# A change to a kernel

A Trainium2 kernel in Tile for eight cores. Each change is traced through the code before it is run; then its result is given, and at the end why.

## The inputs

From the reference program:

~~~python
kernel_name = 'mk_flamingo_gated_d2_seqx_r4_683667'
~~~

The reference program's inputs, by name, type and shape, before any split over the cores:

~~~text
x: bfloat16 [8, 256, 256]
ctx_1024: bfloat16 [8, 256, 256]
g_xattn: bfloat16 [2]
g_ffn: bfloat16 [2]
L0_ffn_gate_w: bfloat16 [32, 256]
L0_ffn_gate_bias: bfloat16 [32]
L0_ffn_w_gate: bfloat16 [32, 128, 256]
L0_ffn_w_up: bfloat16 [32, 128, 256]
L0_ffn_w_down: bfloat16 [32, 256, 128]
L0_ffn_sh_gate: bfloat16 [256, 256]
L0_ffn_sh_up: bfloat16 [256, 256]
L0_ffn_sh_down: bfloat16 [256, 256]
L1_xattn_Wq: bfloat16 [256, 256]
L1_xattn_bq: bfloat16 [256]
L1_xattn_Wk: bfloat16 [256, 256]
L1_xattn_bk: bfloat16 [256]
L1_xattn_Wv: bfloat16 [256, 256]
L1_xattn_bv: bfloat16 [256]
L1_xattn_Wo: bfloat16 [256, 256]
L1_xattn_bo: bfloat16 [256]
L1_ffn_gate_w: bfloat16 [2, 256]
L1_ffn_w1: bfloat16 [2, 256, 1024]
L1_ffn_b1: bfloat16 [2, 1024]
L1_ffn_w2: bfloat16 [2, 1024, 256]
L1_ffn_b2: bfloat16 [2, 256]
L1_ffn_sw1: bfloat16 [256, 1024]
L1_ffn_sb1: bfloat16 [1024]
L1_ffn_sw2: bfloat16 [1024, 256]
L1_ffn_sb2: bfloat16 [256]
~~~

## The kernel

This version passes the check below. Parts that the changes do not touch are left out, as marked.

~~~python
import numpy as np
import ml_dtypes
from concourse import mybir, bass
BF = mybir.dt.bfloat16
F32 = mybir.dt.float32
ACTF = mybir.ActivationFunctionType
ALU = mybir.AluOpType
AX = mybir.AxisListType
NEG = -1.0e30
I32 = mybir.dt.int32
RSQ_MAGIC = float(0x5F3759DF - (1 << 22))
GROUPS = [list(range(8))]
# ... lines 13 to 21 left out
def _constants():
    i = np.arange(128)
    ident = np.eye(128)
# ... lines 25 to 28 left out
    t0h, t1h = b(t0), b(t1)
    t0l, t1l = b(t0 - t0h.astype(np.float64)), b(t1 - t1h.astype(np.float64))
# ... lines 31 to 43 left out
def kernel(tc, ins, outs):
    ET = mybir.EngineType
    with tc.manual_schedule(engines={ET.PE, ET.Activation, ET.DVE, ET.SP}):
        _body(tc, ins, outs)
def _body(tc, ins, outs):
    nc = tc.nc
    V, S, P, T, D = nc.vector, nc.scalar, nc.gpsimd, nc.tensor, nc.sync
    out = outs[0]
    cst_np, offs = _constants()
    cst_d = nc.inline_tensor(cst_np, name="cst")
    with (
        tc.sbuf_pool(name="keep", bufs=1) as kp,
# ... lines 56 to 63 stand in the diff
        def abank(dt=F32, name="a"):
            return pa.tile([128, 512 if dt == F32 else 1024], dt, name=name, tag="a")
        def obank(dt=F32, name="o"):
            return po.tile([128, 512 if dt == F32 else 1024], dt, name=name, tag="o")
        def K(shape, dt, name):
            return kp.tile(shape, dt, name=name)
        def cp(eng, o, i):
            if eng is S:
                S.copy(o, i)
            else:
                eng.tensor_copy(o, i)
        def mm(o, l, r, start, stop):
            T.matmul(o, l, r, start=start, stop=stop, skip_group_check=True)
        x_sb = K([128, 2, 256], BF, "x_sb")
        c_sb = K([128, 2, 256], BF, "c_sb")
# ... lines 79 to 86 stand in the diff
        gts = K([128, 4], F32, "gts")
        graw = K([128, 4], BF, "graw")
        P.dma_start(out=graw[:, 0:2], in_=ins["g_xattn"][:].partition_broadcast(128))
        P.dma_start(out=graw[:, 2:4], in_=ins["g_ffn"][:].partition_broadcast(128))
        gbias = K([128, 32], BF, "gbias")
        P.dma_start(out=gbias[:], in_=ins["L0_ffn_gate_bias"][:].partition_broadcast(128))
        D.dma_start(out=gw[:], in_=ins["L0_ffn_gate_w"][:, :])
        weg = K([128, 4, 256], BF, "weg")
        weu = K([128, 4, 256], BF, "weu")
        wed = K([128, 4, 256], BF, "wed")
        D.dma_start(out=weg[:], in_=ins["L0_ffn_w_gate"].rearrange("e i h -> i e h"))
        D.dma_start(out=weu[:], in_=ins["L0_ffn_w_up"].rearrange("e i h -> i e h"))
        D.dma_start(out=wed[:], in_=ins["L0_ffn_w_down"].rearrange("e (p a) i -> p e (a i)", a=2))
        shg = K([128, 2, 256], BF, "shg")
        shu = K([128, 2, 256], BF, "shu")
        shd = K([128, 2, 256], BF, "shd")
        wk = K([128, 2, 256], BF, "wk")
        wv = K([128, 2, 256], BF, "wv")
        wq = K([128, 2, 256], BF, "wq")
        wo = K([128, 2, 256], BF, "wo")
# ... lines 107 to 109 left out
        brow = K([8, 4, 32], BF, "brow")
        P.memset(brow[:].rearrange("r j d -> r (j d)"), 0.0)
        D.dma_start(out=brow[0:4, :, 0:16], in_=ins["L1_xattn_bq"].rearrange("(s j d) -> s j d", s=4, j=4))
        D.dma_start(out=brow[4:8, :, 0:16], in_=ins["L1_xattn_bk"].rearrange("(s j d) -> s j d", s=4, j=4))
        bvo = K([1, 2, 256], BF, "bvo")
        D.dma_start(out=bvo[0:1, 0, :], in_=ins["L1_xattn_bv"][:].unsqueeze(0))
        D.dma_start(out=bvo[0:1, 1, :], in_=ins["L1_xattn_bo"][:].unsqueeze(0))
        D.dma_start(out=cst[:, nT:], in_=cst_d[:, nT:])
        gw1b = K([128, 2, 256], BF, "gw1b")
        D.dma_start(out=gw1b[:].rearrange("p a f -> p (a f)"), in_=ins["L1_ffn_gate_w"].rearrange("a f -> (a f)").partition_broadcast(128))
        ones = K([128, 512], BF, "ones")
        V.memset(ones[:], 1.0)
        identf = K([128, 128], F32, "identf")
        wkT = K([128, 2, 4, 4, 32], BF, "wkT")
        wqT = K([128, 2, 4, 4, 32], BF, "wqT")
        vv = K([128, 2, 16, 17], BF, "vv")
        mpad = K([128, 2, 4, 128], BF, "mpad")
        P.tensor_copy(identf[:], ident)
        P.memset(wkT[:].rearrange("p c s j d -> p (c s j d)"), 0.0)
        P.memset(wqT[:].rearrange("p c s j d -> p (c s j d)"), 0.0)
        P.memset(vv[:].rearrange("p a h d -> p (a h d)"), 1.0)
        P.memset(mpad[:].rearrange("p a s c -> p (a s c)"), 0.0)
        w1 = K([128, 3, 2, 1024], BF, "w1")
# ... lines 133 to 176 stand in the diff
        csq = K([128, 2, 256], F32, "csq")
        chi = K([128, 2, 256], BF, "chi")
# ... lines 179 to 214 stand in the diff
            T.transpose(ps[:, c * 32:(c + 1) * 32], gw[:, c * 128:(c + 1) * 128], ident[:32, :32])
        S.copy(gwT[:].rearrange("p c e -> p (c e)"), ps[:, 0:64])
        shgT = K([128, 2, 256], BF, "shgT")
        shuT = K([128, 2, 256], BF, "shuT")
        shdT = K([128, 2, 256], BF, "shdT")
        wvT = K([128, 2, 256], BF, "wvT")
        woT = K([128, 2, 256], BF, "woT")
        wegT = K([128, 4, 2, 128], BF, "wegT")
        weuT = K([128, 4, 2, 128], BF, "weuT")
        wedT = K([128, 4, 256], BF, "wedT")
        def e_t(src, dst, e2, eng, bk):
# ... lines 226 to 230 left out
        def d_t(e2, eng, bk):
            ps = bk(BF, name="wtp")
            for ee in range(2):
                for a in range(2):
                    T.transpose(ps[:, (ee * 2 + a) * 128:(ee * 2 + a + 1) * 128], wed[:, e2 * 2 + ee, a * 128:(a + 1) * 128], ident)
            for ee in range(2):
                cp(eng, wedT[:, e2 * 2 + ee, :].rearrange("i (p a) -> i a p", a=2), ps[:, ee * 256:(ee + 1) * 256].rearrange("i (a p) -> i a p", a=2))
        def sq_t(src, dst, eng, bk):
            ps = bk(BF, name="wtp")
            for c in range(2):
                for o in range(2):
                    T.transpose(ps[:, c * 256 + o * 128:c * 256 + (o + 1) * 128], src[:, o, c * 128:(c + 1) * 128], ident)
            cp(eng, dst[:].rearrange("p c o -> p (c o)"), ps[:, 0:512])
        def sq_tp(src, dst, scale, bk):
            ps = bk(BF, name="wtp")
            for c in range(2):
                for o in range(2):
                    T.transpose(ps[:, c * 256 + o * 128:c * 256 + (o + 1) * 128], src[:, o, c * 128:(c + 1) * 128], ident)
            for c in range(2):
                S.activation(dst[:, c, :, :, 0:16], ps[:, c * 256:(c + 1) * 256].rearrange("p (s j d) -> p s j d", s=4, j=4), ACTF.Copy, scale=scale)
        e_t(weg, wegT, 0, S, gbank)
        e_t(weg, wegT, 1, S, gbank)
        e_t(weu, weuT, 0, S, gbank)
        e_t(weu, weuT, 1, S, gbank)
        def h_t(tt):
            tps = abank(name="tps")
            for c in range(2):
# ... lines 258 to 265 stand in the diff
            incs = [cc.remote_dma_broadcast_einops(
                every[:, tt].rearrange("p r c t -> p r (c t)"), hhi[:, tt].rearrange("p c t -> p (c t)"),
                remote_sem=cc.sems[tt], repeat="R p f -> S p R f") for tt in range(2)]
            for tt in range(2):
                cc.wait_inc(cc.sems[tt], incs[tt], acquire=[every[:, tt]])
        lg = obank(name="lg")
        n = 0
        for tt in range(2):
            for c in range(2):
                for hh in (hhi, hlo):
                    mm(lg[:, tt * 32:(tt + 1) * 32], hh[:, tt, c, :], gwT[:, c, :], n == 0, n == 7)
# ... lines 277 to 321 stand in the diff
        cb = K([128, 2, 4, 8, 128], BF, "cb")
        def comb_exchange():
            for tt in range(2):
                T.transpose(cps[0:32, tt * 128:(tt + 1) * 128], comb[:, tt, :], identf[:])
            S.copy(combT[:].rearrange("e a t -> e (a t)"), cps[0:32, 0:256])
            with tc.collective(replica_groups=GROUPS, shared_outs=[call[:, :, :, :]], sems=1) as cc:
                inc = 0
                for tt in range(2):
                    inc += cc.remote_dma_broadcast_einops(
                        call[tt], combT[:, tt, :], remote_sem=cc.sems[0], rearrange="R (S e) t -> S e R t")
                cc.wait_inc(cc.sems[0], inc, acquire=[call[:, :, :, :]])
            for tt in range(2):
# ... lines 334 to 373 stand in the diff
        obs = {}
        def gu(tt, u):
            q, e = u // 4, u % 4
            GU = gbank(name="GU")
            hr = every[:, tt, 2 * q:2 * q + 2]
            for half, w_ in ((0, wegT), (1, weuT)):
# ... lines 380 to 386 stand in the diff
        a2s = {}
        def scale(tt, u):
            q, e = u // 4, u % 4
            a2 = mp.tile([128, 256], BF, name="a2")
            V.tensor_tensor(a2[:], a1s[tt, u][:], cb[:, tt, e, 2 * q:2 * q + 2, :].rearrange("p r t -> p (r t)"), ALU.mult)
            a2s[tt, u] = a2
        def down(tt, u, ev):
            q, e = u // 4, u % 4
            if e == 0:
                obs[tt, q] = obank()
            ob, a2 = obs[tt, q], a2s[tt, u]
            for r in range(2):
                mm(ob[:, r * 256:(r + 1) * 256], a2[:, r * 128:(r + 1) * 128], wedT[:, e, :], e == 0 and r == 0, e == 3 and r == 1)
            if e == 3:
                cp(ev(q), send[:, tt, 2 * q:2 * q + 2, :].rearrange("p r f -> p (r f)"), ob[:])
        def exchange(tt):
            with tc.collective(replica_groups=GROUPS, shared_outs=[part[:, tt]], sems=1) as cc:
                inc = cc.remote_dma_broadcast_einops(part[:, tt], send[:, tt], remote_sem=cc.sems[0], rearrange="R p S f -> S p R f")
# ... lines 405 to 524 stand in the diff
            mm(fo[:, 0:256], ones[0:3, 0:128], b2r[:], True, False)
            order = (4, 5, 0, 1, 2, 3)
            hds = []
            def f2(i):
                for k in range(4):
                    mm(fo[:, 0:256], hds[i][:, k, :], w2[:, order[i] * 4 + k, :], False, i == 5 and k == 3)
            for i, g in enumerate(order):
                ps = gbank(name="hid")
                hd = wp.tile([128, 4, 128], BF, name="hd", tag="hd", bufs=6)
                hds.append(hd)
                for k in range(4):
                    kk = g * 4 + k
                    e, col = kk // 8, (kk % 8) * 128
                    for c in range(2):
                        mm(ps[:, k * 128:(k + 1) * 128], w1[:, e, c, col:col + 128], yT[:, e, c, :], k == 0 and c == 0, k == 3 and c == 1)
                for k in range(4):
                    kk = g * 4 + k
                    if engs[k] == "S":
                        S.activation(hd[:, k, :], ps[:, k * 128:(k + 1) * 128], ACTF.Relu, bias=b1c[:, kk:kk + 1])
                    else:
# ... lines 545 to 551 stand in the diff
            with tc.collective(replica_groups=GROUPS, shared_outs=[oall[:, tt]], sems=1) as cc:
# ... lines 553 to 633 stand in the diff
~~~

## The check

Each version is built for the chip and then run in the instruction-level simulator with its race detector on. The run must end, and the outputs must be finite and agree with the reference within bounds. A version can fail by a data race, a semaphore race, a deadlock, NaN or inf, wrong values, a read of memory that it has not written, or a refusal by the build. The simulator fills memory that was never written with NaN and refuses most reads of bytes that still belong to an earlier tile. Tile gives a tile its slot at its first write; tiles of one tag take their slots in the order in which the code first writes them, while other ready work may be reordered; a deadlock over slots is found when the kernel is built.

## Change 1, to the kernel above

~~~diff
--- before.py
+++ after.py
@@ -56,8 +56,8 @@
         tc.sbuf_pool(name="work", bufs=2) as wp,
         tc.sbuf_pool(name="moe", bufs=6) as mp,
         tc.psum_pool(name="psg", bufs=3) as pg,
-        tc.psum_pool(name="psa", bufs=3) as pa,
-        tc.psum_pool(name="pso", bufs=2) as po,
+        tc.psum_pool(name="psa", bufs=4) as pa,
+        tc.psum_pool(name="pso", bufs=1) as po,
     ):
         def gbank(dt=F32, name="g"):
             return pg.tile([128, 512 if dt == F32 else 1024], dt, name=name, tag="g")
@@ -79,8 +79,8 @@
         cst = K([128, cst_np.shape[1]], BF, "cst_sb")
         gw = K([32, 256], BF, "gw")
         nT = offs[4][1]
+        D.dma_start(out=x_sb[:], in_=ins["x"][0].rearrange("(a p) f -> p a f", p=128))
         D.dma_start(out=c_sb[:], in_=ins["ctx_1024"][0].rearrange("(a p) f -> p a f", p=128))
-        D.dma_start(out=x_sb[:], in_=ins["x"][0].rearrange("(a p) f -> p a f", p=128))
         D.dma_start(out=cst[:, 0:nT], in_=cst_d[:, 0:nT])
         C = [cst[:, a:b] for a, b in offs]
         t0h, t0l, t1h, t1l, ident, mS0, mS1, mT, mB = C
@@ -133,44 +133,45 @@
         w2 = K([128, 24, 256], BF, "w2")
         b1r = K([24, 128], BF, "b1r")
         b2r = K([3, 256], BF, "b2r")
-        def load_ffn(gate):
-            P.tensor_copy(b1r[0:1, 0:1], gate)
-            P.tensor_copy(b2r[0:1, 0:1], gate)
-            for e in range(3):
+        def load_ffn(gate, first):
+            if first:
+                D.dma_start(out=b1r[0:16, :], in_=ins["L1_ffn_b1"].rearrange("e (k p) -> (e k) p", p=128))
+                D.dma_start(out=b1r[16:24, :], in_=ins["L1_ffn_sb1"].rearrange("(k p) -> k p", p=128))
+                D.dma_start(out=b2r[0:2, :], in_=ins["L1_ffn_b2"][:, :])
+                D.dma_start(out=b2r[2:3, :], in_=ins["L1_ffn_sb2"][:].unsqueeze(0))
+            for e in ((2,) if first else (0, 1)):
                 P.tensor_copy(w1[0:1, e, 0, 0:1], gate)
                 P.tensor_copy(w2[0:1, 8 * e, 0:1], gate)
-            D.dma_start(out=b1r[0:16, :], in_=ins["L1_ffn_b1"].rearrange("e (k p) -> (e k) p", p=128))
-            D.dma_start(out=b1r[16:24, :], in_=ins["L1_ffn_sb1"].rearrange("(k p) -> k p", p=128))
-            D.dma_start(out=b2r[0:2, :], in_=ins["L1_ffn_b2"][:, :])
-            D.dma_start(out=b2r[2:3, :], in_=ins["L1_ffn_sb2"][:].unsqueeze(0))
-            for e in range(2):
-                D.dma_start(out=w1[:, e], in_=ins["L1_ffn_w1"][e].rearrange("(c p) h -> p c h", p=128))
-                D.dma_start(out=w2[:, 8 * e:8 * e + 8], in_=ins["L1_ffn_w2"][e].rearrange("(k p) f -> p k f", p=128))
-            D.dma_start(out=w1[:, 2], in_=ins["L1_ffn_sw1"].rearrange("(c p) h -> p c h", p=128))
-            D.dma_start(out=w2[:, 16:24], in_=ins["L1_ffn_sw2"].rearrange("(k p) f -> p k f", p=128))
-        def rsqrt(rs, var, n, name):
-            vh = wp.tile([128, n], F32, name="vh_" + name)
-            na = wp.tile([128, n], F32, name="na_" + name)
-            V.tensor_scalar(vh[:], var, 1e-5, 0.5, ALU.add, ALU.mult)
-            V.tensor_scalar(rs.bitcast(I32), vh[:].bitcast(I32), -0.5, RSQ_MAGIC, ALU.mult, ALU.add)
-            for _ in range(2):
-                V.tensor_tensor(na[:], rs, rs, ALU.mult)
-                V.tensor_tensor(na[:], na[:], vh[:], ALU.mult)
-                V.scalar_tensor_tensor(rs, na[:], 1.5, rs, ALU.subtract, ALU.mult)
-        def stats(src, name):
-            st = wp.tile([128, 6], F32, name="st_" + name)
-            mv = wp.tile([128, 2], F32, name="mv_" + name)
-            rs = wp.tile([128, 1], F32, name="rs_" + name)
-            V.bn_stats(st[:], src)
-            V.bn_aggr(mv[:], st[:])
+                w1d = ins["L1_ffn_sw1"] if e == 2 else ins["L1_ffn_w1"][e]
+                w2d = ins["L1_ffn_sw2"] if e == 2 else ins["L1_ffn_w2"][e]
+                D.dma_start(out=w1[:, e], in_=w1d.rearrange("(c p) h -> p c h", p=128))
+                D.dma_start(out=w2[:, 8 * e:8 * e + 8], in_=w2d.rearrange("(k p) f -> p k f", p=128))
+        def rsqrt(rs, var, name):
             vh = wp.tile([128, 1], F32, name="vh_" + name)
             na = wp.tile([128, 1], F32, name="na_" + name)
-            V.tensor_scalar(vh[:], mv[:, 1:2], 1e-5, 0.5, ALU.add, ALU.mult)
-            V.tensor_scalar(rs[:].bitcast(I32), vh[:].bitcast(I32), -0.5, RSQ_MAGIC, ALU.mult, ALU.add)
+            V.tensor_scalar(vh[:], var, 1e-5, 0.5, ALU.add, ALU.mult)
+            yield
+            V.tensor_scalar(rs.bitcast(I32), vh[:].bitcast(I32), -0.5, RSQ_MAGIC, ALU.mult, ALU.add)
+            yield
             for _ in range(2):
-                V.scalar_tensor_tensor(na[:], rs[:], vh[:], rs[:], ALU.mult, ALU.mult)
-                V.scalar_tensor_tensor(rs[:], na[:], 1.5, rs[:], ALU.subtract, ALU.mult)
-            return mv, rs
+                V.scalar_tensor_tensor(na[:], rs, vh[:], rs, ALU.mult, ALU.mult)
+                yield
+                V.scalar_tensor_tensor(rs, na[:], 1.5, rs, ALU.subtract, ALU.mult)
+                yield
+        def rsqrt_act(rs, var):
+            S.activation(rs, var, ACTF.Ln, bias=eps[:])
+            S.activation(rs, rs, ACTF.Exp, scale=-0.5)
+        def run(g, n=1000):
+            for _ in range(n):
+                if next(g, "end") == "end":
+                    return False
+            return True
+        def robin(*gs):
+            gs = list(gs)
+            while gs:
+                gs = [g for g in gs if run(g, 1)]
+        eps = K([128, 1], F32, "eps")
+        V.memset(eps[:], 1e-5)
         wps = obank(name="warm")
         for _ in range(5):
             mm(wps[:], ones[:, 0:128], ones[:], True, True)
@@ -179,36 +180,56 @@
         clo = K([128, 2, 256], BF, "clo")
         for a in range(2):
             S.activation(csq[:, a, :], c_sb[:, a, :], ACTF.Square)
-        for a in range(2):
-            V.tensor_tensor(chi[:, a, :], c_sb[:, a, :], c_sb[:, a, :], ALU.mult)
-        for a in range(2):
-            V.tensor_tensor(clo[:, a, :], csq[:, a, :], chi[:, a, :], ALU.subtract)
-        Rps = [abank(name="Rps"), gbank(name="Rps")]
-        for n, (m, c_) in enumerate(((t0h, chi), (t0l, chi), (t0h, clo))):
-            mm(Rps[0][:, 0:256], m, c_[:, 0, :], n == 0, n == 2)
-        for n, (m, c_, a) in enumerate(((t1h, chi, 0), (t1l, chi, 0), (t1h, clo, 0), (t0h, chi, 1), (t0l, chi, 1), (t0h, clo, 1))):
-            mm(Rps[1][:, 0:256], m, c_[:, a, :], n == 0, n == 5)
         S.activation(gts[:], graw[:], ACTF.Tanh)
         tgx0, tgx1, tgf0, tgf1 = (gts[:, k:k + 1] for k in range(4))
-        st = K([128, 2, 6], F32, "st_a")
-        mva = K([128, 2, 2], F32, "mv_a")
-        rsa = K([128, 2], F32, "rs_a")
-        for tt in range(2):
-            V.bn_stats(st[:, tt, :], x_sb[:, tt, :])
-        for tt in range(2):
-            V.bn_aggr(mva[:, tt, :], st[:, tt, :])
-        rsqrt(rsa[:], mva[:, :, 1], 2, "a")
-        V.tensor_scalar(rsa[:], rsa[:], tgx0, None, ALU.mult)
         x1 = K([128, 2, 256], F32, "x1")
         hln = K([128, 2, 256], F32, "hln")
         hhi = K([128, 2, 2, 128], BF, "hhi")
         hlo = K([128, 2, 2, 128], BF, "hlo")
-        for tt in range(2):
+        mva = K([128, 2, 2], F32, "mv_a")
+        rsa = K([128, 2], F32, "rs_a")
+        Rps = [abank(name="Rps"), abank(name="Rps")]
+        def xstats(tt):
+            st = wp.tile([128, 6], F32, name="st_a")
+            V.bn_stats(st[:], x_sb[:, tt, :])
+            yield
+            V.bn_aggr(mva[:, tt, :], st[:])
+            yield
+            rs = rsa[:, tt:tt + 1]
+            yield from rsqrt(rs, mva[:, tt, 1:2], "a")
+            V.tensor_tensor(rs, rs, tgx0, ALU.mult)
+            yield
+        def csplit():
+            for a in range(2):
+                yield
+                V.tensor_tensor(chi[:, a, :], c_sb[:, a, :], c_sb[:, a, :], ALU.mult)
+            for a in range(2):
+                yield
+                V.tensor_tensor(clo[:, a, :], csq[:, a, :], chi[:, a, :], ALU.subtract)
+        robin(xstats(0), xstats(1), csplit())
+        for n, (m, c_) in enumerate(((t0h, chi), (t0l, chi), (t0h, clo))):
+            mm(Rps[0][:, 0:256], m, c_[:, 0, :], n == 0, n == 2)
+        for n, (m, c_, a) in enumerate(((t1h, chi, 0), (t1l, chi, 0), (t0h, chi, 1), (t0l, chi, 1), (t1h, clo, 0), (t0h, clo, 1))):
+            mm(Rps[1][:, 0:256], m, c_[:, a, :], n == 0, n == 5)
+        def ln0(tt):
+            if tt:
+                yield
+                yield
             tmp = wp.tile([128, 256], F32, name="tmpA")
             V.scalar_tensor_tensor(tmp[:], x_sb[:, tt, :], mva[:, tt, 0:1], Rps[tt][:, 0:256], ALU.subtract, ALU.mult)
+            yield
             V.scalar_tensor_tensor(x1[:, tt, :], tmp[:], rsa[:, tt:tt + 1], x_sb[:, tt, :], ALU.mult, ALU.add)
-            mv, rs = stats(x1[:, tt, :], "b")
+            yield
+            st = wp.tile([128, 6], F32, name="st_b")
+            mv = wp.tile([128, 2], F32, name="mv_b")
+            rs = wp.tile([128, 1], F32, name="rs_b")
+            V.bn_stats(st[:], x1[:, tt, :])
+            yield
+            V.bn_aggr(mv[:], st[:])
+            yield
+            yield from rsqrt(rs[:], mv[:, 1:2], "b")
             V.tensor_scalar(hln[:, tt, :], x1[:, tt, :], mv[:, 0:1], rs[:], ALU.subtract, ALU.mult)
+        robin(ln0(0), ln0(1))
         gwT = K([128, 2, 32], BF, "gwT")
         ps = obank(BF, name="gwtp")
         for c in range(2):
@@ -258,8 +279,12 @@
                 T.transpose(tps[:, c * 128:(c + 1) * 128], hln[:, tt, c * 128:(c + 1) * 128], identf[:])
             S.copy(hhi[:, tt].rearrange("p c t -> p (c t)"), tps[:, 0:256])
             V.tensor_tensor(hlo[:, tt].rearrange("p c t -> p (c t)"), tps[:, 0:256], hhi[:, tt].rearrange("p c t -> p (c t)"), ALU.subtract)
+        d_t(0, S, gbank)
+        d_t(1, S, gbank)
+        sq_t(shg, shgT, S, gbank)
         h_t(0)
-        d_t(0, S, gbank)
+        sq_t(shu, shuT, S, gbank)
+        sq_t(shd, shdT, S, gbank)
         h_t(1)
         every = K([128, 2, 8, 2, 128], BF, "every")
         with tc.collective(replica_groups=GROUPS, shared_outs=[every[:]], sems=2) as cc:
@@ -277,45 +302,69 @@
                     n += 1
         ex = wp.tile([128, 2, 32], F32, name="ex")
         S.activation(ex[:].rearrange("p a e -> p (a e)"), lg[:, 0:64], ACTF.Exp, scale=-1.0)
-        sc0 = wp.tile([128, 2, 32], F32, name="sc0")
-        V.tensor_scalar(ex[:], ex[:], 1.0, None, ALU.add)
-        V.reciprocal(sc0[:], ex[:])
-        sc = wp.tile([128, 2, 32], F32, name="sc")
-        V.tensor_tensor(sc[:], sc0[:], gbias[:].unsqueeze(1).to_broadcast([128, 2, 32]), ALU.add)
-        s4 = sc[:].rearrange("p a (g k) -> p (a g) k", k=4)
-        mx = wp.tile([128, 16, 2], F32, name="mx")
-        mn = wp.tile([128, 16, 2], F32, name="mn")
-        V.tensor_tensor(mx[:], s4[:, :, 0:2], s4[:, :, 2:4], ALU.max)
-        V.tensor_tensor(mn[:], s4[:, :, 0:2], s4[:, :, 2:4], ALU.min)
-        t1_ = wp.tile([128, 16], F32, name="t1_")
-        t2_ = wp.tile([128, 16], F32, name="t2_")
-        t3_ = wp.tile([128, 16], F32, name="t3_")
-        V.tensor_tensor(t1_[:], mx[:, :, 0], mx[:, :, 1], ALU.max)
-        V.tensor_tensor(t2_[:], mx[:, :, 0], mx[:, :, 1], ALU.min)
-        V.tensor_tensor(t3_[:], mn[:, :, 0], mn[:, :, 1], ALU.max)
-        V.tensor_tensor(t2_[:], t2_[:], t3_[:], ALU.max)
-        gsx = wp.tile([128, 2, 12], F32, name="gsx")
-        V.memset(gsx[:], 1.0e30)
-        V.tensor_tensor(gsx[:, :, 0:8], t1_[:].rearrange("p (a g) -> p a g", a=2), t2_[:].rearrange("p (a g) -> p a g", a=2), ALU.add)
-        comb = wp.tile([128, 2, 32], F32, name="comb")
-        for tt in range(2):
-            v8 = wp.tile([128, 8], F32, name="v8")
-            rep = wp.tile([128, 12], F32, name="rep")
-            V.max(v8[:], gsx[:, tt, :])
-            V.match_replace(rep[:], v8[:], gsx[:, tt, :], NEG)
-            msk = wp.tile([128, 8, 4], F32, name="msk")
-            V.scalar_tensor_tensor(msk[:], rep[:, 0:8].unsqueeze(2).to_broadcast([128, 8, 4]), NEG, sc[:, tt, :].rearrange("p (g k) -> p g k", k=4), ALU.is_equal, ALU.mult)
-            mskf = msk[:].rearrange("p g k -> p (g k)")
-            w8 = wp.tile([128, 8], F32, name="w8")
-            rep2 = wp.tile([128, 32], F32, name="rep2")
-            V.max(w8[:], mskf)
-            V.match_replace(rep2[:], w8[:], mskf, NEG)
-            ssum = wp.tile([128, 1], F32, name="ssum")
-            selw = wp.tile([128, 32], F32, name="selw")
-            V.scalar_tensor_tensor(selw[:], rep2[:], NEG, sc0[:, tt, :], ALU.is_equal, ALU.mult, accum_out=ssum[:])
-            V.tensor_scalar(ssum[:], ssum[:], 1e-20, None, ALU.add)
-            V.reciprocal(ssum[:], ssum[:])
-            V.tensor_scalar(comb[:, tt, :], selw[:], ssum[:], 2.5, ALU.mult, ALU.mult)
+        S.preload_act_table_set("silu_and_others")
+        load_ffn(every[0:1, 1, 7, 1, 0:1], True)
+        comb = K([128, 2, 32], F32, "comb")
+        def router():
+            sc0 = wp.tile([128, 2, 32], F32, name="sc0")
+            V.tensor_scalar(ex[:], ex[:], 1.0, None, ALU.add)
+            yield
+            V.reciprocal(sc0[:], ex[:])
+            yield
+            sc = wp.tile([128, 2, 32], F32, name="sc")
+            V.tensor_tensor(sc[:], sc0[:], gbias[:].unsqueeze(1).to_broadcast([128, 2, 32]), ALU.add)
+            yield
+            s4 = sc[:].rearrange("p a (g k) -> p (a g) k", k=4)
+            mx = wp.tile([128, 16, 2], F32, name="mx")
+            mn = wp.tile([128, 16, 2], F32, name="mn")
+            V.tensor_tensor(mx[:], s4[:, :, 0:2], s4[:, :, 2:4], ALU.max)
+            V.tensor_tensor(mn[:], s4[:, :, 0:2], s4[:, :, 2:4], ALU.min)
+            yield
+            t1_ = wp.tile([128, 16], F32, name="t1_")
+            t2_ = wp.tile([128, 16], F32, name="t2_")
+            t3_ = wp.tile([128, 16], F32, name="t3_")
+            V.tensor_tensor(t1_[:], mx[:, :, 0], mx[:, :, 1], ALU.max)
+            V.tensor_tensor(t2_[:], mx[:, :, 0], mx[:, :, 1], ALU.min)
+            V.tensor_tensor(t3_[:], mn[:, :, 0], mn[:, :, 1], ALU.max)
+            yield
+            V.tensor_tensor(t2_[:], t2_[:], t3_[:], ALU.max)
+            yield
+            gsx = wp.tile([128, 2, 12], F32, name="gsx")
+            V.memset(gsx[:, :, 8:12], 1.0e30)
+            V.tensor_tensor(gsx[:, :, 0:8], t1_[:].rearrange("p (a g) -> p a g", a=2), t2_[:].rearrange("p (a g) -> p a g", a=2), ALU.add)
+            yield
+            def pick(tt):
+                v8 = wp.tile([128, 8], F32, name="v8")
+                rep = wp.tile([128, 12], F32, name="rep")
+                V.max(v8[:], gsx[:, tt, :])
+                yield
+                V.match_replace(rep[:], v8[:], gsx[:, tt, :], NEG)
+                yield
+                msk = wp.tile([128, 8, 4], F32, name="msk")
+                V.scalar_tensor_tensor(msk[:], rep[:, 0:8].unsqueeze(2).to_broadcast([128, 8, 4]), NEG, sc[:, tt, :].rearrange("p (g k) -> p g k", k=4), ALU.is_equal, ALU.mult)
+                yield
+                mskf = msk[:].rearrange("p g k -> p (g k)")
+                w8 = wp.tile([128, 8], F32, name="w8")
+                rep2 = wp.tile([128, 32], F32, name="rep2")
+                V.max(w8[:], mskf)
+                yield
+                V.match_replace(rep2[:], w8[:], mskf, NEG)
+                yield
+                ssum = wp.tile([128, 1], F32, name="ssum")
+                selw = wp.tile([128, 32], F32, name="selw")
+                V.scalar_tensor_tensor(selw[:], rep2[:], NEG, sc0[:, tt, :], ALU.is_equal, ALU.mult, accum_out=ssum[:])
+                yield
+                V.tensor_scalar(ssum[:], ssum[:], 1e-20, None, ALU.add)
+                yield
+                V.reciprocal(ssum[:], ssum[:])
+                yield
+                V.tensor_scalar(comb[:, tt, :], selw[:], ssum[:], 2.5, ALU.mult, ALU.mult)
+            p0, p1 = pick(0), pick(1)
+            more = True
+            while more:
+                more = run(p0, 1)
+                more = run(p1, 1) or more
+                yield
         cps = obank(name="cps")
         combT = K([32, 2, 128], BF, "combT")
         call = nc.dram_tensor("call", [2, 4, 8, 128], BF)
@@ -334,40 +383,60 @@
                 for e in range(0, 4, 2):
                     D.dma_start(out=cb[:, tt, e:e + 2].rearrange("p e r t -> p (e r t)"),
                                 in_=call[tt, e:e + 2].rearrange("e r t -> (e r t)").partition_broadcast(128))
-            load_ffn(cb[0:1, 1, 3, 0, 0:1])
-        d_t(1, S, gbank)
-        sq_t(shg, shgT, S, gbank)
-        sq_t(shu, shuT, S, gbank)
-        sq_t(shd, shdT, S, gbank)
-        gps, ups = abank(name="sgp"), abank(name="sup")
-        for w_, ps in ((shgT, gps), (shuT, ups)):
-            for m in range(2):
-                for c in range(2):
-                    mm(ps[:, m * 256:(m + 1) * 256], w_[:, c, m * 128:(m + 1) * 128], hhi[:, :, c, :], m == 0 and c == 0, m == 1 and c == 1)
+            load_ffn(cb[0:1, 1, 3, 0, 0:1], False)
         ssg = mp.tile([128, 512], BF, name="ssg")
         sact = K([128, 2, 256], BF, "sact")
-        S.activation(ssg[:], gps[:], ACTF.Silu)
-        sq_tp(wk, wkT, 1.0, gbank)
         cT = K([128, 2, 256], BF, "cT")
-        sq_t(c_sb, cT, S, gbank)
-        ps = obank(BF, name="btp")
-        T.transpose(ps[:, 0:8], brow[:].rearrange("r j d -> r (j d)"), ident[:8, :8])
         bqk = K([128, 8], F32, "bqk")
         nrow = K([128, 1], F32, "nrow")
-        V.tensor_reduce(nrow[:], ident.rearrange("p (j d) -> p j d", d=32)[:, :, 16:17], AX.XY, ALU.add, negate=True)
-        V.tensor_copy(bqk[:], ps[:, 0:8])
-        V.tensor_scalar(bqk[:, 0:4], bqk[:, 0:4], 0.25, None, ALU.mult)
-        V.tensor_scalar(bqk[:, 4:8], bqk[:, 4:8], nrow[:], None, ALU.add)
-        V.tensor_tensor(sact[:].rearrange("p m t -> p (m t)"), ssg[:], ups[:], ALU.mult)
         kT = K([128, 4, 256], BF, "kT")
-        for s2 in range(2):
-            ps = abank(name="kps")
+        x1s = K([128, 2, 256], F32, "x1s")
+        def prep():
+            gps, ups = abank(name="sgp"), abank(name="sup")
+            for w_, ps in ((shgT, gps), (shuT, ups)):
+                for m in range(2):
+                    for c in range(2):
+                        mm(ps[:, m * 256:(m + 1) * 256], w_[:, c, m * 128:(m + 1) * 128], hhi[:, :, c, :], m == 0 and c == 0, m == 1 and c == 1)
+            S.activation(ssg[:], gps[:], ACTF.Silu)
+            yield
+            V.tensor_tensor(sact[:].rearrange("p m t -> p (m t)"), ssg[:], ups[:], ALU.mult)
+            sq_tp(wk, wkT, 1.0, abank)
+            yield
+            sq_t(c_sb, cT, S, abank)
+            ps = abank(BF, name="btp")
+            T.transpose(ps[:, 0:8], brow[:].rearrange("r j d -> r (j d)"), ident[:8, :8])
+            V.tensor_reduce(nrow[:], ident.rearrange("p (j d) -> p j d", d=32)[:, :, 16:17], AX.XY, ALU.add, negate=True)
+            V.tensor_copy(bqk[:], ps[:, 0:8])
+            yield
+            sq_t(wv, wvT, S, abank)
+            V.tensor_scalar(bqk[:, 0:4], bqk[:, 0:4], 0.25, None, ALU.mult)
+            V.tensor_scalar(bqk[:, 4:8], bqk[:, 4:8], nrow[:], None, ALU.add)
+            yield
+            for s2 in range(2):
+                ps = abank(name="kps")
+                for s_ in range(2):
+                    for c in range(2):
+                        mm(ps[:, s_ * 256:(s_ + 1) * 256], wkT[:, c, s2 * 2 + s_].rearrange("p j d -> p (j d)"), cT[:, c, :], s_ == 0 and c == 0, s_ == 1 and c == 1)
+                for s_ in range(2):
+                    S.activation(kT[:, s2 * 2 + s_, :], ps[:, s_ * 256:(s_ + 1) * 256], ACTF.Identity, bias=bqk[:, 4 + 2 * s2 + s_:5 + 2 * s2 + s_])
+                yield
+            ps = abank(name="vps")
             for s_ in range(2):
+                mm(ps[:, s_ * 256:(s_ + 1) * 256], ones[0:1, 0:128], bvo[0:1, 0, :], s_ == 0, False)
                 for c in range(2):
-                    mm(ps[:, s_ * 256:(s_ + 1) * 256], wkT[:, c, s2 * 2 + s_].rearrange("p j d -> p (j d)"), cT[:, c, :], s_ == 0 and c == 0, s_ == 1 and c == 1)
-            for s_ in range(2):
-                S.activation(kT[:, s2 * 2 + s_, :], ps[:, s_ * 256:(s_ + 1) * 256], ACTF.Identity, bias=bqk[:, 4 + 2 * s2 + s_:5 + 2 * s2 + s_])
-        comb_exchange()
+                    mm(ps[:, s_ * 256:(s_ + 1) * 256], cT[:, c, s_ * 128:(s_ + 1) * 128], wvT[:, c, :], False, s_ == 1 and c == 1)
+            S.copy(vv[:, :, :, 0:16], ps[:].rearrange("p (a h d) -> p a h d", a=2, d=16))
+            yield
+            sq_tp(wq, wqT, 0.25, abank)
+            yield
+            sq_t(wo, woT, S, abank)
+            yield
+            sps = abank(name="sps")
+            for tt in range(2):
+                for m in range(2):
+                    mm(sps[:, tt * 256:(tt + 1) * 256], sact[:, m, tt * 128:(tt + 1) * 128], shdT[:, m, :], tt == 0 and m == 0, tt == 1 and m == 1)
+            V.scalar_tensor_tensor(x1s[:].rearrange("p a f -> p (a f)"), sps[:], tgf0, x1[:].rearrange("p a f -> p (a f)"), ALU.mult, ALU.add)
+            yield
         send = K([128, 2, 8, 256], BF, "send")
         part = K([128, 2, 8, 256], BF, "part")
         a1s = {}
@@ -380,7 +449,7 @@
                 for c in range(2):
                     mm(GU[:, half * 256:half * 256 + 256], w_[:, e, c, :], hr[:, :, c, :], half == 0 and c == 0, half == 1 and c == 1)
             sg = mp.tile([128, 256], BF, name="sg")
-            a1 = mp.tile([128, 256], BF, name="a1", bufs=22)
+            a1 = mp.tile([128, 256], BF, name="a1", bufs=26)
             S.activation(sg[:], GU[:, 0:256], ACTF.Silu)
             V.tensor_tensor(a1[:], sg[:], GU[:, 256:512], ALU.mult)
             a1s[tt, u] = a1
@@ -405,120 +474,155 @@
                 cc.wait_inc(cc.sems[0], inc, acquire=[part[:, tt]])
         osend = K([128, 2, 256], BF, "osend")
         oall = K([128, 2, 8, 256], BF, "oall")
-        x1s = K([128, 2, 256], F32, "x1s")
         x2s, q2s, x3s, yTs = {}, {}, {}, {}
-        def att1(tt, B):
-            ps = B(name="red")
+        lock = [None]
+        def layer1(tt, engs):
+            ps = gbank(name="red")
             for r in range(8):
                 mm(ps[:, 0:256], ident, part[:, tt, r, :], r == 0, r == 7)
-            yield
+            yield 1.3
             x2 = wp.tile([128, 256], F32, name="x2")
-            x2s[tt] = x2
             V.scalar_tensor_tensor(x2[:], ps[:, 0:256], tgf0, x1s[:, tt, :], ALU.mult, ALU.add)
-            mv, rs = stats(x2[:], "c")
-            yield
+            st = wp.tile([128, 6], F32, name="st_c")
+            mv = wp.tile([128, 2], F32, name="mv_c")
+            rs = wp.tile([128, 1], F32, name="rs_c")
+            V.bn_stats(st[:], x2[:])
+            V.bn_aggr(mv[:], st[:])
+            mS = mS1 if tt else mS0
+            k0 = 64 * tt
+            sbk = {}
+            def smask(r, j):
+                sbk[r, j] = abank(name="S")
+                mm(sbk[r, j][:, 0:384].rearrange("p (s k) -> p s k", s=2), ident, mS.unsqueeze(1).to_broadcast([128, 2, 192]), True, False)
+            def claim():
+                if lock[0] is None:
+                    lock[0] = tt
+                    for j in range(4):
+                        smask(0, j)
+                return lock[0] == tt
+            claim()
+            yield 1.0
+            rsqrt_act(rs[:], mv[:, 1:2])
+            yield 0.7
             xn = wp.tile([128, 256], BF, name="xn")
             V.tensor_scalar(xn[:], x2[:], mv[:, 0:1], rs[:], ALU.subtract, ALU.mult)
-            yield
-            ps = B(BF, name="xtp")
+            yield 0.45
+            ps = gbank(BF, name="xtp")
             for c in range(2):
                 T.transpose(ps[:, c * 128:(c + 1) * 128], xn[:, c * 128:(c + 1) * 128], ident)
             xnT = wp.tile([128, 2, 128], BF, name="xnT")
             S.copy(xnT[:].rearrange("p c t -> p (c t)"), ps[:, 0:256])
-            yield
-            qps = B(name="qps")
+            yield 0.8
+            qps = gbank(name="qps")
             for s_ in range(4):
                 for c in range(2):
                     mm(qps[:, s_ * 128:(s_ + 1) * 128], wqT[:, c, s_].rearrange("p j d -> p (j d)"), xnT[:, c, :], s_ == 0 and c == 0, s_ == 3 and c == 1)
-            yield
+            yield 0.7
             q1 = wp.tile([128, 4, 128], BF, name="q1")
             bq_b = bqk[:, 0:4].unsqueeze(2).to_broadcast([128, 4, 128])
             V.tensor_tensor(q1[:], qps[:].rearrange("p (s t) -> p s t", s=4), bq_b, ALU.add)
-            yield
-            mS = mS1 if tt else mS0
-            k0 = 64 * tt
-            for rnd in range(2):
+            yield 0.75
+            def smm(r, j, s_):
+                mm(sbk[r, j][:, s_ * 192:(s_ + 1) * 192], q1[32 * j:32 * j + 32, r * 2 + s_, :], kT[32 * j:32 * j + 32, r * 2 + s_, k0:k0 + 192], False, s_ == 1)
+            while lock[0] != tt and not claim():
+                yield None
+            for s_ in range(2):
                 for j in range(4):
-                    sb_ = B(name="S")
-                    mm(sb_[:, 0:384].rearrange("p (s k) -> p s k", s=2), ident, mS.unsqueeze(1).to_broadcast([128, 2, 192]), True, False)
-                    for s_ in range(2):
-                        mm(sb_[:, s_ * 192:(s_ + 1) * 192], q1[32 * j:32 * j + 32, rnd * 2 + s_, :], kT[32 * j:32 * j + 32, rnd * 2 + s_, k0:k0 + 192], False, s_ == 1)
-                    V.tensor_reduce(mpad[:, tt, rnd * 2:rnd * 2 + 2, 32 * j + 16], sb_[:, 0:384].rearrange("p (s k) -> p s k", s=2), AX.X, ALU.max)
-                    yield
-            mps = B(name="mps")
+                    smm(0, j, s_)
+            yield 0.5
+            for r in range(2):
+                for j in range(4):
+                    V.tensor_reduce(mpad[:, tt, r * 2:r * 2 + 2, 32 * j + 16], sbk[r, j][:, 0:384].rearrange("p (s k) -> p s k", s=2), AX.X, ALU.max)
+                    yield 0.47
+                    if r == 0:
+                        smask(1, j)
+                        for s_ in range(2):
+                            smm(1, j, s_)
+            mps = gbank(name="mps")
             for s_ in range(4):
                 mm(mps[:, s_ * 128:(s_ + 1) * 128], mpad[:, tt, s_, :], ident, s_ == 0, s_ == 3)
+            sak = []
+            for j in range(4):
+                sak.append(abank(name="SA"))
+                mm(sak[j][:].rearrange("p (s k) -> p s k", s=4), ident, mT.unsqueeze(1).to_broadcast([128, 4, 128]), True, False)
+            yield 0.5
             q2 = wp.tile([128, 4, 128], BF, name="q2")
             V.tensor_tensor(q2[:], q1[:], mps[:].rearrange("p (s t) -> p s t", s=4), ALU.add)
-            q2s[tt] = q2
-            yield
-        def att2(tt):
-            x2, q2 = x2s[tt], q2s[tt]
+            yield 0.8
             pA = wp.tile([128, 4, 4, 128], BF, name="pA")
             pB = wp.tile([128, 4, 4, 64], BF, name="pB")
+            for s_ in range(4):
+                for j in range(4):
+                    mm(sak[j][:, s_ * 128:(s_ + 1) * 128], kT[32 * j:32 * j + 32, s_, 128 * tt:128 * tt + 128], q2[32 * j:32 * j + 32, s_, :], False, s_ == 3)
+            yield 0.5
+            kb0, q0, pb = (128, 64, 0) if tt == 0 else (64, 0, 64)
+            sbb = []
             for j in range(4):
-                sa_ = abank(name="SA")
-                mm(sa_[:].rearrange("p (s k) -> p s k", s=4), ident, mT.unsqueeze(1).to_broadcast([128, 4, 128]), True, False)
+                S.activation(pA[:, j].rearrange("p s q -> p (s q)"), sak[j][:], ACTF.Exp)
+                yield 0.48
+                sbb.append(abank(name="SB"))
+                mm(sbb[j][pb:pb + 64, 0:256].rearrange("p (s k) -> p s k", s=4), ident[pb:pb + 64, pb:pb + 64], mB[pb:pb + 64, :].unsqueeze(1).to_broadcast([64, 4, 64]), True, False)
                 for s_ in range(4):
-                    mm(sa_[:, s_ * 128:(s_ + 1) * 128], kT[32 * j:32 * j + 32, s_, 128 * tt:128 * tt + 128], q2[32 * j:32 * j + 32, s_, :], False, s_ == 3)
-                S.activation(pA[:, j].rearrange("p s q -> p (s q)"), sa_[:], ACTF.Exp)
-                yield
-            kb0, q0, pb = (128, 64, 0) if tt == 0 else (64, 0, 64)
-            for j in range(4):
-                sb_ = abank(name="SB")
-                mm(sb_[pb:pb + 64, 0:256].rearrange("p (s k) -> p s k", s=4), ident[pb:pb + 64, pb:pb + 64], mB[pb:pb + 64, :].unsqueeze(1).to_broadcast([64, 4, 64]), True, False)
-                for s_ in range(4):
-                    mm(sb_[pb:pb + 64, s_ * 64:(s_ + 1) * 64], kT[32 * j:32 * j + 32, s_, kb0:kb0 + 64], q2[32 * j:32 * j + 32, s_, q0:q0 + 64], False, s_ == 3)
-                S.activation(pB[pb:pb + 64, j].rearrange("p s q -> p (s q)"), sb_[pb:pb + 64, 0:256], ACTF.Exp)
-                yield
-            pv = abank(name="pv")
+                    mm(sbb[j][pb:pb + 64, s_ * 64:(s_ + 1) * 64], kT[32 * j:32 * j + 32, s_, kb0:kb0 + 64], q2[32 * j:32 * j + 32, s_, q0:q0 + 64], False, s_ == 3)
+            lock[0] = None
+            pv = gbank(name="pv")
             pv3 = pv[:, 0:272].rearrange("p (h d) -> p h d", d=17)
             for n in range(16):
                 h = (n % 4) * 4 + n // 4
                 mm(pv3[:, h, :], pA[:, h % 4, h // 4, :], vv[:, tt, h, :], n == 0, False)
+            for j in range(4):
+                S.activation(pB[pb:pb + 64, j].rearrange("p s q -> p (s q)"), sbb[j][pb:pb + 64, 0:256], ACTF.Exp)
+                yield 0.26
             for n in range(16):
                 h = (n % 4) * 4 + n // 4
                 mm(pv3[q0:q0 + 64, h, :], pB[pb:pb + 64, h % 4, h // 4, :], vv[pb:pb + 64, 1 - tt, h, :], False, n == 15)
-            yield
+            yield 0.7
             rec = wp.tile([128, 16, 1], F32, name="rec")
             V.reciprocal(rec[:], pv3[:, :, 16:17])
             cx = wp.tile([128, 16, 16], BF, name="cx")
             V.tensor_tensor(cx[:], pv3[:, :, 0:16], rec[:].to_broadcast([128, 16, 16]), ALU.mult)
-            yield
-            ps = obank(BF, name="cxtp")
+            yield 0.8
+            ps = gbank(BF, name="cxtp")
             for c in range(2):
                 T.transpose(ps[:, c * 128:(c + 1) * 128], cx[:].rearrange("p h d -> p (h d)")[:, c * 128:(c + 1) * 128], ident)
             cxT = wp.tile([128, 2, 128], BF, name="cxT")
             S.copy(cxT[:].rearrange("p c t -> p (c t)"), ps[:, 0:256])
-            yield
-            ps = obank(name="aps")
+            yield 0.8
+            ps = gbank(name="aps")
             mm(ps[:, 0:256], ones[0:1, 0:128], bvo[0:1, 1, :], True, False)
             for c in range(2):
                 mm(ps[:, 0:256], cxT[:, c, :], woT[:, c, :], False, c == 1)
-            yield
+            yield 0.6
             x3 = wp.tile([128, 256], F32, name="x3")
             x3s[tt] = x3
             V.scalar_tensor_tensor(x3[:], ps[:, 0:256], tgx1, x2[:], ALU.mult, ALU.add)
-            mv, rs = stats(x3[:], "d")
-            yield
+            st = wp.tile([128, 6], F32, name="st_d")
+            mv = wp.tile([128, 2], F32, name="mv_d")
+            rs = wp.tile([128, 1], F32, name="rs_d")
+            V.bn_stats(st[:], x3[:])
+            V.bn_aggr(mv[:], st[:])
+            yield 1.0
+            rsqrt_act(rs[:], mv[:, 1:2])
             junk = wp.tile([128, 256], F32, name="junk")
             sd = wp.tile([128, 1], F32, name="sd")
             V.scalar_tensor_tensor(junk[:], x3[:], mv[:, 0:1], gwd[:], ALU.subtract, ALU.mult, accum_out=sd[:])
+            yield 0.7
             r0 = wp.tile([128, 1], F32, name="r0")
-            V.tensor_scalar(r0[:], sd[:], 0.0, rs[:], ALU.is_ge, ALU.mult)
             y = wp.tile([128, 2, 256], BF, name="y")
             V.tensor_scalar(y[:, 1, :], x3[:], mv[:, 0:1], rs[:], ALU.subtract, ALU.mult)
+            V.tensor_scalar(r0[:], sd[:], 0.0, rs[:], ALU.is_ge, ALU.mult)
             V.tensor_scalar(y[:, 0, :], x3[:], mv[:, 0:1], r0[:], ALU.subtract, ALU.mult)
-            yield
-            ps = obank(BF, name="ytp")
-            for k in (2, 3, 0, 1):
-                T.transpose(ps[:, k * 128:(k + 1) * 128], y[:, k // 2, (k % 2) * 128:(k % 2 + 1) * 128], ident)
+            yield 0.5
             yT = wp.tile([128, 3, 2, 128], BF, name="yT")
             yTs[tt] = yT
-            S.copy(yT[:, 2].rearrange("p c t -> p (c t)"), ps[:, 256:512])
-            V.tensor_copy(yT[:, 0].rearrange("p c t -> p (c t)"), ps[:, 0:256])
+            for w_, dst in ((1, 2), (0, 0)):
+                ps = gbank(BF, name="ytp")
+                for c in range(2):
+                    T.transpose(ps[:, c * 128:(c + 1) * 128], y[:, w_, c * 128:(c + 1) * 128], ident)
+                cp(S if w_ else V, yT[:, dst].rearrange("p c t -> p (c t)"), ps[:, 0:256])
             V.tensor_tensor(yT[:, 1], yT[:, 2], yT[:, 0], ALU.subtract)
-            yield
+            yield 0.8
+            yield from ffn(tt, engs)
         def ffn(tt, engs):
             yT = yTs[tt]
             fo = obank(name="fo")
@@ -545,7 +649,7 @@
                         V.tensor_scalar(hd[:, k, :], ps[:, k * 128:(k + 1) * 128], b1c[:, kk:kk + 1], 0.0, ALU.add, ALU.max)
                 if i >= 2:
                     f2(i - 2)
-                yield
+                yield 0.9
             f2(4)
             f2(5)
             V.scalar_tensor_tensor(osend[:, tt, :], fo[:, 0:256], tgf1, x3s[tt][:], ALU.mult, ALU.add)
@@ -553,81 +657,50 @@
                 inc = cc.remote_dma_broadcast_einops(oall[:, tt], osend[:, tt, :], remote_sem=cc.sems[0], repeat="R p f -> S p R f")
                 cc.wait_inc(cc.sems[0], inc, acquire=[oall[:, tt]])
             D.dma_start(out=out[:, tt * 128:(tt + 1) * 128, :].rearrange("r p f -> p r f"), in_=oall[:, tt])
-            yield
-        def run(g, n=1000):
-            for _ in range(n):
-                if next(g, "end") == "end":
-                    return
-        late = []
-        def late_prep():
-            sq_t(wv, wvT, S, abank)
-            yield
-            ps = abank(name="vps")
-            for s_ in range(2):
-                mm(ps[:, s_ * 256:(s_ + 1) * 256], ones[0:1, 0:128], bvo[0:1, 0, :], s_ == 0, False)
-                for c in range(2):
-                    mm(ps[:, s_ * 256:(s_ + 1) * 256], cT[:, c, s_ * 128:(s_ + 1) * 128], wvT[:, c, :], False, s_ == 1 and c == 1)
-            S.copy(vv[:, :, :, 0:16], ps[:].rearrange("p (a h d) -> p a h d", a=2, d=16))
-            yield
-            sq_tp(wq, wqT, 0.25, abank)
-            yield
-            sq_t(wo, woT, S, abank)
-            yield
-            sps = abank(name="sps")
-            for tt in range(2):
-                for m in range(2):
-                    mm(sps[:, tt * 256:(tt + 1) * 256], sact[:, m, tt * 128:(tt + 1) * 128], shdT[:, m, :], tt == 0 and m == 0, tt == 1 and m == 1)
-            V.scalar_tensor_tensor(x1s[:].rearrange("p a f -> p (a f)"), sps[:], tgf0, x1[:].rearrange("p a f -> p (a f)"), ALU.mult, ALU.add)
-            yield
-        lp = late_prep()
-        for u in range(16):
-            gu(0, u)
-            if u >= 11:
-                run(lp, 1)
+            yield 0.1
         gwd = K([128, 256], F32, "gwd")
         P.tensor_tensor(gwd[:], gw1b[:, 0, :], gw1b[:, 1, :], ALU.subtract)
+        b1c = K([128, 24], F32, "b1c")
+        R, lp = router(), prep()
+        run(lp, 1)
+        exchanged = False
+        for u in range(22):
+            gu(u // 16, u % 16)
+            if not run(R, 2) and not exchanged:
+                exchanged = True
+                comb_exchange()
+            run(lp, 1)
+        run(lp)
         scale(0, 0)
         scale(0, 1)
         for u in range(16):
             if u + 2 < 16:
                 scale(0, u + 2)
             down(0, u, lambda q: V if q % 2 else S)
+            if u % 4 == 3:
+                gu(1, 6 + u // 2 - 1)
+                gu(1, 6 + u // 2)
         exchange(0)
-        b1c = K([128, 24], F32, "b1c")
-        A1 = att1(0, abank)
-        for u in range(3):
-            gu(1, u)
+        gu(1, 14)
+        gu(1, 15)
+        S.preload_act_table_set("natural_log_exp_and_others")
+        ps = abank(BF, name="b1tp")
+        T.transpose(ps[:, 0:24], b1r[:], ident[:24, :24])
+        V.tensor_copy(b1c[:], ps[:, 0:24])
         scale(1, 0)
         scale(1, 1)
         for u in range(16):
-            if u + 3 < 16:
-                gu(1, u + 3)
             if u + 2 < 16:
                 scale(1, u + 2)
-            down(1, u, lambda q: S)
-            if u == 1:
-                ps = abank(BF, name="b1tp")
-                T.transpose(ps[:, 0:24], b1r[:], ident[:24, :24])
-                V.tensor_copy(b1c[:], ps[:, 0:24])
-            if u >= 3:
-                run(A1, 2 if u in (9, 10, 11, 12) else 1)
-        run(A1)
+            down(1, u, lambda q: V if q % 2 else S)
         exchange(1)
-        A2 = att2(0)
-        B1 = att1(1, gbank)
-        run(A2, 14)
-        run(B1, 2)
-        run(A2)
-        run(B1, 5)
-        F0 = ffn(0, "SSSS")
-        for _ in range(4):
-            run(B1, 2)
-            run(F0, 1)
-        run(B1)
-        B2 = att2(1)
-        for _ in range(3):
-            run(B2, 3)
-            run(F0, 1)
-        run(F0)
-        run(B2)
-        run(ffn(1, "SVSV"))
+        streams = [[0.0, layer1(0, "SSVS")], [4.0, layer1(1, "SVSV")]]
+        while streams:
+            st_ = min(streams, key=lambda z: z[0])
+            d = next(st_[1], "end")
+            if d == "end":
+                streams.remove(st_)
+            elif d is None:
+                st_[0] = min(z[0] for z in streams if z is not st_) + 0.01
+            else:
+                st_[0] += d
~~~

### Trace

1. Hunks in order.
 - Pools: `psa` 3→4 banks, `pso` 2→1, `psg` stays 3.
 - The `x` and `ctx` loads swap on SP.
 - `load_ffn` splits into (biases, e=2) and (e=0,1). `rsqrt` becomes a generator, `stats` goes, and `rsqrt_act`, `run`, `robin` and `eps` arrive.
 - Stats, split and first layer norm are interleaved; both `Rps` come from `abank`.
 - `d_t(1)` and three `sq_t` calls move around `h_t`.
 - The router becomes a generator, `comb` moves to `kp`, and a table preload and `load_ffn(..., True)` are added.
 - `prep()` merges the earlier preparation and uses `abank`. `a1` goes from 22 to 26 buffers.
 - `layer1` replaces `att1`/`att2`, with a lock on the "a" banks; `fo` comes from the single "o" bank.
 - The driver is rewritten with two timed streams.

2. PSUM size: 3+4+1 = 8 banks, each tile 512 fp32 or 1024 bf16 = 2 KiB. The Trainium skill gives 8 banks of 2 KiB, so this fits. SBUF: `a1` adds 4×512 = 2048 bytes per partition, `comb` falls from two slots to one, `eps` adds little. The total cannot be formed and the growth is small.

3. Generator logic. `rsqrt` forms na = rs·vh·rs and rs = (na−1.5)·rs. The sign flips twice in two trips, so it ends positive. `xstats` fills `mva[:, tt, :]` before `mva[:, tt, 1:2]` is read; `gts` is written by the Tanh issued earlier. `csplit` writes `clo` after `chi`, and both end inside `robin` before the `mm` lines. The reordered terms of `Rps[1]` are the same six, with start at n=0. `ln0` uses two tiles each of `tmpA`, `st_b`, `mv_b`, `rs_b`, `vh_b`, `na_b`, against bufs=2.

4. Split load. First call: `b1r`, `b2r`, then e=2 into `w1[:, 2]` and `w2[:, 16:24]`. Second call: e=0,1 into `w2[:, 0:8]` and `w2[:, 8:16]`. All are covered once. The gate `every[0:1, 1, 7, 1, 0:1]` lies within [128,2,8,2,128] and follows `cc.wait_inc(..., acquire=[every[:, tt]])`. SP then waits on this Pool copy; does anything that produces `every` need later SP work? `hhi` is written before the collective from loads already issued, so no cycle shows.

5. Router count. Seven yields reach `gsx`. Each `pick` yields 8 times; the `more` loop makes 9 trips, so 9 yields, 16 in total. `run(R, 2)` consumes 16 over u=0..7, and at u=8 it returns False. `comb_exchange()` then runs once, with both last `comb[:, tt, :]` writes already issued on VectorE. `gsx[:, :, 8:12]` by memset and `0:8` by the add cover all 12 columns before `V.max`.

6. The single "o" bank before layer 1: `warm`, `gwtp`, `lg`, `cps`, then `obs`. `lg` is last read by the Exp into `ex`, before the `cps` transposes. `cps` is read by `S.copy` in `comb_exchange`, before `down`. Each `obs[tt, q]` is read at e==3, before the next q's first `mm`. No two are needed together.

7. `prep()` has ten yields: one run before the loop and 22 inside it are enough. Order is `sact` → `wkT` → `cT`, `bqk` → `wvT` → `kT` twice → `vv` → `wqT` → `woT` → `x1s`. `shgT`, `shuT`, `shdT` are filled around `h_t`; `hhi` is complete for both halves. At most `gps`, `ups` and two others are open in 4 "a" banks, and each reader is issued in the same or next trip. `x1s` comes before `layer1` reads it. VectorE ops there take at most one PSUM tensor input: `ssg` is SBUF, `ups` PSUM; `sps` PSUM, `x1` SBUF.

8. `gu` coverage: the loop gives (0,0..15) and (1,0..5). At u=3: 6,7; u=7: 8,9; u=11: 10,11; u=15: 12,13; then 14,15. All 32 once. `a1` holds 22, 24, 26; the 27th, at u=11, reuses a slot already read by `scale(0, 0)`. `a2` runs two ahead with 6 buffers. VectorE's `scale(0, 0)` waits for `cb`, whose exchange was issued at u=8 and needs nothing after that. The gates hold.

9. Does the one "o" bank deadlock when both `ffn` streams open `fo`? The driver's clock, stream 0: red 0, claim 1.3, q1 4.95, smm 5.7, eight reductions from 6.2 to 9.96, q2 10.46, SA 11.26, exp 11.76, lock freed at 13.68, pB loop until 14.72, rec 15.42, cxtp 16.22, aps 17.02, x3 17.62, y 19.32, yT 19.82, ffn 20.62. Six trips of 0.9 end with `osend` at 26.02. Stream 1: starts 4.0, its claim fails at 5.3, waits from 9.7, claims at 13.69, reductions 14.19 to 17.95, SA 19.25, lock freed 21.67, pv2 22.71, x3 25.61, ffn 28.61. `fo` of stream 1 is written after stream 0's final read is issued. No overlap. `hd` with 6 buffers is likewise reused only after.

10. "a" banks under the lock. Stream 0 holds `sbk[0, 0..3]` = 4. `V.tensor_reduce` of (0,j) precedes `smask(1, j)`, which takes the freed bank; `sak` follows all r=1 reductions; `sbb[j]` follows the Exp of `sak[j]`. Never more than 4 are needed.

11. The lock is freed while `sbb[0..3]` still await their Exp. Stream 1 issues `smask(0, 0..3)` at 13.69, when only pB0's Exp is issued; pB1..3 come at 13.94, 14.20, 14.46. Can PE block ScalarE? Those Exps read `sbb` matmuls that precede `smask` on PE. Stream 1's next ScalarE op is at 19.75, far behind. VectorE's reductions at 14.19 and 14.66 wait on PE, and PE waits on ScalarE only; stream 0's `rec` waits for pv2, which PE reaches once those masks pass. No cycle closes.

12. "g" banks: `pv` stays open from 13.68 to 15.42, and PE must still add pB at 14.72. In that interval stream 1 takes no "g" tile; its `red`, `xtp`, `qps` are already read. For stream 1's `pv` (21.67 to 22.71) stream 0 takes one `hid` at 22.42. Three banks suffice, even if slots rotate.

13. Accumulation: each `smask` starts its bank over all columns that `smm` adds to, on 128 partitions; the same for `sak`. The Trainium skill says `first_mm` clears the bank's bits, so an interleaved stream could harm only a shared bank; each tile here owns its bank. The new s-outer, j-inner order puts row tile j into bank j, so different row tiles go to different banks. `sbb` writes and is read on `pb:pb+64` only.

14. `rsqrt_act` gives exp(−0.5·ln(var+1e-5)), with `eps` set by memset. var is non-negative, so it is finite. The Trainium skill says one set holds both exp and ln. Silu ends with `gu(1, 15)` before the second preload. Whether the builder accepts `preload_act_table_set` is not visible in the printed lines.

15. `ytp`: y[:, 1] goes to `yT[:, 2]`, y[:, 0] to `yT[:, 0]`, as the former column halves did; the difference is issued after both. `b1c` and `gwd` are written before the streams start. When stream 1 yields None, stream 0 still exists, so `min` is not empty.

16. No fault was found. The riskiest access is stream 1's `smask(0, j)` into banks still read by stream 0; it is closed by the `sbb` Exps needing only earlier PE work. The remaining doubt is the unseen preload call and the SBUF total. The forecast is a pass.

Verdict before the run: it passes the check (chance of passing: 82 in 100).

### Result

The version passed the check.

## Why change 1 passed

A near version deadlocked:

~~~text
concourse.bass_interp.DeadlockException: Deadlock detected!
Tile S_1045 (needed by I-1046, InstMatmult from kernel.py::76) is waiting for a slot of tag 'a' of pool 'psa' (bufs=4); all of that tag's slots are held by S_1001, S_1003, S_1005, S_1007.
If the tiles on a line above must be live at the same time, raise bufs= for their tag or give some of them another tag.
Core 0, ins I-1048, InstMatmult from kernel.py::76 deadlocked waiting for instruction I-1046, InstMatmult from kernel.py::76 to start in instruction I-1048
Core 0, ins I-1050, InstMatmult from kernel.py::76 deadlocked waiting for instruction I-1048, InstMatmult from kernel.py::76 to start in instruction I-1050
[cut]
~~~

From that version to this one:

~~~diff
--- before.py
+++ after.py
@@ -476,4 +476,5 @@
         oall = K([128, 2, 8, 256], BF, "oall")
         x2s, q2s, x3s, yTs = {}, {}, {}, {}
+        lock = [None]
         def layer1(tt, engs):
             ps = gbank(name="red")
@@ -494,6 +495,11 @@
                 sbk[r, j] = abank(name="S")
                 mm(sbk[r, j][:, 0:384].rearrange("p (s k) -> p s k", s=2), ident, mS.unsqueeze(1).to_broadcast([128, 2, 192]), True, False)
-            for j in range(4):
-                smask(0, j)
+            def claim():
+                if lock[0] is None:
+                    lock[0] = tt
+                    for j in range(4):
+                        smask(0, j)
+                return lock[0] == tt
+            claim()
             yield 1.0
             rsqrt_act(rs[:], mv[:, 1:2])
@@ -519,4 +525,6 @@
             def smm(r, j, s_):
                 mm(sbk[r, j][:, s_ * 192:(s_ + 1) * 192], q1[32 * j:32 * j + 32, r * 2 + s_, :], kT[32 * j:32 * j + 32, r * 2 + s_, k0:k0 + 192], False, s_ == 1)
+            while lock[0] != tt and not claim():
+                yield None
             for s_ in range(2):
                 for j in range(4):
@@ -557,4 +565,5 @@
                 for s_ in range(4):
                     mm(sbb[j][pb:pb + 64, s_ * 64:(s_ + 1) * 64], kT[32 * j:32 * j + 32, s_, kb0:kb0 + 64], q2[32 * j:32 * j + 32, s_, q0:q0 + 64], False, s_ == 3)
+            lock[0] = None
             pv = gbank(name="pv")
             pv3 = pv[:, 0:272].rearrange("p (h d) -> p h d", d=17)
@@ -689,7 +698,9 @@
         while streams:
             st_ = min(streams, key=lambda z: z[0])
-            d = next(st_[1], None)
-            if d is None:
+            d = next(st_[1], "end")
+            if d == "end":
                 streams.remove(st_)
+            elif d is None:
+                st_[0] = min(z[0] for z in streams if z is not st_) + 0.01
             else:
                 st_[0] += d
~~~

The pass holds because the four banks of tag `a` serve one stream's score tiles at a time. The easiest break is stream 1, started at 4.0: at 5.3 it reaches its first masks, while stream 0, which wrote `sbk[0, 0..3]` at 1.3, issues its `smm` matmuls only at 5.7. Here `claim()` finds `lock[0]` set to 0 and returns False, so no mask is issued. Stream 1 parks at `yield None` from 9.7 and claims at 13.69, after `lock[0] = None` at 13.68.

The near version has the bare loop `smask(0, j)` in place of the claim. Its `S_1045` wants a slot held by `S_1001`, `S_1003`, `S_1005`, `S_1007`, which are stream 0's four mask tiles of 1.3: the 36 tiles and instructions that the driver issues after them, up to stream 1's first mask at 5.3, fill the ids 1009 to 1044 exactly. `I-1048` and `I-1050` queue behind `I-1046`, two ids apart like consecutive masks. Stream 0's `smm`, issued later on the same engine, cannot pass them, so the reductions that free the slots never run.

The deciding rule comes from the message and the code: a first write waits for a slot, and under `tc.manual_schedule` with `ET.PE` listed the matmuls behind it on the PE wait too.

At 13.69 the four slots still hold `sbb`, but their Exps need only matmuls issued earlier. A chip run is not run.

The trace in hindsight. Steps 9, 10 and 11 decided it: "its claim fails at 5.3", four tiles held, and the handover at 13.69. The recounted clock agrees, as do 16 router yields, ten `prep` yields, 32 `gu` calls and the 27th `a1` at u=11.

Step 12 is false in "(21.67 to 22.71) stream 0 takes one `hid`": `rec` reads that `pv` at 23.41, so the span holds two, at 22.42 and 23.32. ScalarE and, for one quarter under "SSVS", VectorE read each `hid` in its own trip, so three banks still suffice.

Step 11 is too narrow in "PE waits on ScalarE only": the second pass over `pv` at 14.72 also queues behind stream 1's `smask(1, 0)` of 14.66, which waits for VectorE's reduction of 14.19. That reduction stands before `rec` on VectorE, so still no cycle closes.

Steps 14 and 16 left open the builder's view of `preload_act_table_set` and the SBUF total; the pass settles both for the build.

To carry over. When two interleaved streams share a tag whose slots one stream fills completely, check in the engine's issue order whether the second stream's first write comes before the first stream's remaining matmuls on those tiles. If a lock prevents it, check that after the release every reader freeing a slot needs only earlier work.
